# A change to a kernel

A Trainium2 kernel in raw Bass. Each change is traced through the code before it is run; then its result is given, and at the end why.

## The inputs

From the reference program:

~~~python
kernel_name = 'mk_conv_seq_d4_conv_nchw256_r2_3ae6a3'
~~~

The reference program's inputs, by name, type and shape:

~~~text
x: float32 [4, 128, 96, 96]
L0_conv_mag_w: float32 [128, 128]
L0_conv_mag_b: float32 [128]
L0_conv_phase_w: float32 [256, 256]
L0_conv_phase_b: float32 [256]
L0_conv_mag_gamma: float32 [128]
L0_conv_mag_beta: float32 [128]
L0_conv_mag_mean: float32 [128]
L0_conv_mag_var: float32 [128]
L0_conv_phase_gamma: float32 [256]
L0_conv_phase_beta: float32 [256]
L0_conv_phase_mean: float32 [256]
L0_conv_phase_var: float32 [256]
L0_conv_alpha: float32 [1]
L1_conv_cv1_w: float32 [64, 128]
L1_conv_cv1_b: float32 [64]
L1_conv_scale_w: float32 [1, 64, 1, 1]
L1_conv_in_proj_w: float32 [128, 64]
L1_conv_conv_w: float32 [64, 1, 3, 3]
L1_conv_conv_b: float32 [64]
L1_conv_x_proj_w: float32 [4, 10, 64]
L1_conv_dt_w: float32 [4, 64, 8]
L1_conv_dt_b: float32 [4, 64]
L1_conv_A_logs: float32 [256, 1]
L1_conv_Ds: float32 [256]
L1_conv_ln_g: float32 [64]
L1_conv_ln_b: float32 [64]
L1_conv_out_proj_w: float32 [64, 64]
L1_conv_cv2_w: float32 [128, 64]
L1_conv_cv2_b: float32 [128]
L2_conv_cpe1_w: float32 [128, 1, 3, 3]
L2_conv_cpe1_b: float32 [128]
L2_conv_n1_g: float32 [128]
L2_conv_n1_b: float32 [128]
L2_conv_inproj_w: float32 [128, 128]
L2_conv_inproj_b: float32 [128]
L2_conv_actproj_w: float32 [128, 128]
L2_conv_actproj_b: float32 [128]
L2_conv_dwc_w: float32 [128, 1, 3, 3]
L2_conv_dwc_b: float32 [128]
L2_conv_qk_w: float32 [128, 256]
L2_conv_qk_b: float32 [256]
L2_conv_lepe_w: float32 [128, 1, 3, 3]
L2_conv_lepe_b: float32 [128]
L2_conv_outproj_w: float32 [128, 128]
L2_conv_outproj_b: float32 [128]
L2_conv_cpe2_w: float32 [128, 1, 3, 3]
L2_conv_cpe2_b: float32 [128]
L2_conv_n2_g: float32 [128]
L2_conv_n2_b: float32 [128]
L2_conv_fc1_w: float32 [128, 512]
L2_conv_fc1_b: float32 [512]
L2_conv_fc2_w: float32 [512, 128]
L2_conv_fc2_b: float32 [128]
L3_conv_weight: float32 [128, 128, 3, 3]
~~~

## The kernel

This version passes the check below. Parts that the changes do not touch are left out, as marked.

~~~python
from contextlib import ExitStack
import numpy as np
import concourse.bass as bass
from concourse import mybir
F32 = mybir.dt.float32
BF16 = mybir.dt.bfloat16
ACT = mybir.ActivationFunctionType
ALU = mybir.AluOpType
ds = bass.ds
P = 128
CM = 64
ROWS = 8
HALF = ROWS // 2
# ... lines 14 to 22 left out
HOST_COLS = ["mag_b", "mag_gamma", "mag_beta", "mag_mean", "mag_var", "ph_b", "ph_gamma", "ph_beta", "ph_mean", "ph_var",
             "alpha", "l1_dtb0", "l1_dtb1", "l1_A0", "l1_A1", "l1_gb", "l1_scale", "l1_cb", "l1_cv1b", "cv2_b",
             "cpe1_b", "n1_g", "n1_b", "in_b", "act_b", "dwc_b", "q_b", "lepe_b", "out_b", "cpe2_b", "n2_g", "n2_b",
             "fc2_b", "fc1_b", "taps", "l1taps", "l1_D"]
CHIP_COLS = ["fc1_o", "mag_s", "mag_o", "mag_ns", "mag_no", "ph_s", "ph_o", "ph_ns", "ph_no", "nalpha", "xz_b",
             "in_o", "act_o", "q_b1", "q_nb", "w3_s", "spare", "zero", "one", "eps", "tiny", "Dsum", "root", "root2"]
def tap_column(tap):
    return 3 * (tap[0] + 1) + tap[1] + 1
def pipelined(eng, count, stages):
    deepest = max(lag for lag, _ in stages)
    def step(t, parity, whole):
        for lag, stage in stages:
            if whole or 0 <= t - lag < count:
                stage(t - lag, (parity - lag) % 2)
    start = min(deepest + 1, count)
    pairs = (count - 1 - start) // 2
    for t in range(start):
        step(t, t % 2, False)
    if pairs >= 2:
        with eng.Fori(0, pairs, 1) as k:
            for u in range(2):
                step(2 * k + (start + u), (start + u) % 2, True)
        start += 2 * pairs
    for t in range(start, count + deepest):
        step(t, t % 2, False)
# ... lines 48 to 65 left out
def overlapped(eng, count, runs):
    def blocks(t):
        return [[t - start - lag for lag, _ in stages] for start, stages in runs]
    def active(t):
        found = []
        for n, bs in enumerate(blocks(t)):
            if any(0 <= b < count for b in bs):
                if not all(1 <= b <= count - 2 for b in bs):
                    return None
                found.append(n)
        return found
    stop = max(start + max(lag for lag, _ in stages) for start, stages in runs) + count
    t = 0
    while t < stop:
        inside, pairs = active(t), 0
        while inside and t + 2 * pairs + 1 < stop and active(t + 2 * pairs) == inside == active(t + 2 * pairs + 1):
            pairs += 1
        if pairs >= 2:
            with eng.Fori(0, pairs, 1) as k:
                for u in range(2):
                    for n in inside:
                        start, stages = runs[n]
                        for lag, stage in stages:
                            stage(2 * k + (t + u - start - lag), (t + u - start - lag) % 2)
            t += 2 * pairs
            continue
        for bs, (start, stages) in zip(blocks(t), runs):
            for b, (lag, stage) in zip(bs, stages):
                if 0 <= b < count:
                    stage(b, b % 2)
        t += 1
def build(nc, t, out):
    B, _, S, _ = t["x"].shape
    NB = S // ROWS
    N = S * S
    BLK = ROWS * S
    HC = HALF * S
    SP = S + 2
    NT = BLK // P
    REGION = max(SP * SP, 25 * BLK // 2)
    QUARTER = BLK // 4
    GROUP = HALF * SP
    REP = 4 * GROUP
    scratch = {c: nc.dram_tensor("scratch_" + c, [P, SP * SP], F32).ap() for c in ("cpe1", "dwc", "lepe")}
    def done(i, b):
        return i * NB + (b + (1 + CREDIT))
# ... lines 112 to 116 left out
    with ctx:
# ... lines 118 to 124 left out
        bu_flat = psum[:, 4:6, :].rearrange("p a c -> p (a c)")[:, 0:BLK]
        def rows_of(ap):
            return ap.rearrange("p a (r w) -> p a r w", w=S)
        R = [sb(f"region{k}", [P, REGION]) for k in range(4)]
        def padded(k):
            return R[k][:, 0:SP * SP].rearrange("p (h w) -> p h w", w=SP)
        def flat(k, b):
            return R[k][:, ds(BLK * b, BLK)]
        def prow(k, b, dh=0, dw=0, rows=ROWS, skip=0):
            return padded(k)[:, ds(ROWS * b + (1 + dh + skip), rows), 1 + dw:1 + dw + S]
        work = sb("work", [P, 6 * BLK + 2 * REP])
        def tile(n):
            return work[:, n * BLK:(n + 1) * BLK]
        def region_tile(k, n):
            return R[k][:, n * BLK:(n + 1) * BLK]
# ... lines 140 to 162 left out
        convs = ("cpe1", "dwc", "lepe", "cpe2")
        diag = {c: [mat(f"{c}_{n}") for n in range(9 - CHAIN)] for c in convs if c == "cpe2"}
# ... lines 165 to 174 left out
        def sided(i, conv, b, taps):
            return i * (6 * NB) + (b * 2 + (convs.index(conv) * 2 * NB + taps))
        def termed(i, b):
            return i * NB + (b + 1)
        groups = {"fc1_b": 4, "taps": 36, "l1taps": 6, "l1_D": 4, "fc1_o": 4}
# ... lines 180 to 187 left out
        def tap_weight(conv, tap):
            return col("taps", 9 * convs.index(conv) + tap_column(tap))
# ... lines 190 to 199 left out
        def signal(name, owner):
            s = sem(name)
            block_signals.append((s, owner))
            return s
# ... lines 204 to 243 left out
        e2_act = signal("e2_act", "a")
        e2_conv = signal("e2_conv", "p")
        e2_sum = signal("e2_sum", "v")
        e2_v = signal("e2_v", "a")
        f1_stage = signal("f1_stage", "a")
        f1_mm = signal("f1_mm", "p")
        f1_bias = signal("f1_bias", "v")
        f1_min = signal("f1_min", "a")
        f1_exp = signal("f1_exp", "a")
        f1_vT = signal("f1_vT", "a")
        f1_k = signal("f1_k", "v")
        f1_kc = signal("f1_kc", "v")
        f1_ks = signal("f1_ks", "v")
        f1_kv = signal("f1_kv", "p")
        f1_ksum = signal("f1_ksum", "g")
        f1_sum_begun = sem("f1_sum_begun")
        f1_tab = [sem(f"f1_tab{n}") for n in range(2)]
        image_begun = sem("image_begun")
        kv_pe = sem("kv_pe")
        kv_vec = sem("kv_vec")
        f2_q = signal("f2_q", "p")
        f2_min = signal("f2_min", "a")
        f2_exp = signal("f2_exp", "a")
        f2_phi = signal("f2_phi", "v")
        f2_qc = signal("f2_qc", "g")
        f2_qs = signal("f2_qs", "g")
        f2_den = signal("f2_den", "p")
        f2_log = signal("f2_log", "a")
        f2_z = signal("f2_z", "a")
        f2_num = signal("f2_num", "p")
        f2_phiz = signal("f2_phiz", "v")
# ... lines 275 to 281 stand in the diff
        v_stored = sem("v_stored")
        x_stored = [sem(f"x_stored{n}") for n in range(2)]
        x_shifted = [sem(f"x_shifted{n}") for n in range(2)]
        ti_stored = [sem(f"ti_stored{n}") for n in range(2)]
        ti_shifted = [sem(f"ti_shifted{n}") for n in range(2)]
        shift_begun = sem("shift_begun")
        rows_seen = sem("rows_seen")
        side_taps = sem("side_taps")
        v_shifted = [sem(f"v_shifted{n}") for n in range(2)]
        g_fc1 = signal("g_fc1", "p")
        g_gelu = signal("g_gelu", "a")
        g_fc2 = signal("g_fc2", "p")
        g_x3 = signal("g_x3", "v")
        g_tap7 = signal("g_tap7", "v")
        g_t = signal("g_t", "v")
        g_yc = signal("g_yc", "p")
        g_sq = signal("g_sq", "a")
        g_var = signal("g_var", "p")
        g_log = signal("g_log", "a")
        g_rstd = signal("g_rstd", "a")
        g_tn = signal("g_tn", "v")
        g_sign = signal("g_sign", "a")
        h_mm = signal("h_mm", "p")
        h_scale = signal("h_scale", "a")
        h_store = [sem(f"h_store{n}") for n in range(2)]
        borders = sem("borders")
        term_done = {n: sem(f"term_done{n}") for n in TERM_TAPS}
        tap_done = [sem(f"tap_done{n}") for n in range(CHAIN)]
        l0_steps = sem("l0_steps")
        l0_join = sem("l0_join")
        setup_steps = sem("setup_steps")
# ... lines 313 to 319 left out
        def all_done(eng, i, *signals):
            eng.wait_ge(ready, 1)
            for s in signals:
                k = 4 if s is g_fc1 or s is g_gelu else 1
                eng.wait_ge(s, i * (NB * k) + (NB + CREDIT) * k)
# ... lines 325 to 357 left out
        for conv in shifted:
            for q in range(4):
                c0 = at["taps"] + 9 * convs.index(conv) + 6 * (q % 2)
# ... lines 361 to 377 left out
        def is_first(b):
            return isinstance(b, int) and b == 0
        def following(b):
            return b if isinstance(b, int) and b == NB - 1 else b + 1
        def kcs(p):
            return R[3][:, (2 + 2 * p) * BLK:(4 + 2 * p) * BLK].rearrange("p (n c) -> p n c", n=NT)
# ... lines 384 to 390 left out
        def signs():
            return R[0][:, :].bitcast(BF16)[:, SP * SP:2 * SP * SP].rearrange("p (h w) -> p h w", w=SP)
        def pad_rows(k, b, parts, up=0):
            return padded(k)[parts, ds(ROWS * b + (1 - up), ROWS), 1:1 + S].rearrange("p (a r) w -> p a r w", a=2)
# ... lines 395 to 397 left out
        def shifted_rows(p):
            return work[:, 6 * BLK + p * REP:6 * BLK + (p + 1) * REP]
# ... lines 400 to 406 left out
        high = [R[2][:, 5 * BLK + p * 9 * S:5 * BLK + (p + 1) * 9 * S].rearrange("p (r w) -> p r w", w=S)
# ... lines 408 to 421 left out
        def _(sp):
# ... lines 423 to 430 left out
            def load_x(i):
                def stage(b, p):
# ... lines 433 to 437 left out
                    sp.dma_start(x_tile[p], t["x"][ds(i, 1), :, ds(ROWS * b, ROWS), :]
                                 .rearrange("a c h w -> (a c) (h w)")).then_inc(x_in[p], 16)
                return stage
            def store(i):
                def stage(b, p):
                    sp.wait_ge(h_scale, done(i, b))
                    sp.dma_start(out[ds(i, 1), :, ds(ROWS * b, ROWS), :].rearrange("a c h w -> (a c) (h w)"),
                                 tile(p)).then_inc(h_store[p], 16)
                return stage
            def middle(i):
                def load_tok_table(b, p):
                    if is_first(b):
                        sp.wait_ge(e2_sum, done(i, (8 * BLK - 1) // SP // ROWS + 1))
# ... lines 451 to 455 left out
                def stored_rows(b):
                    return ds(ROWS * SP * b, (ROWS + 2 if isinstance(b, int) and b == NB - 1 else ROWS) * SP)
                def fetch_shifted(conv, b, p, landed_sem):
                    for q in range(4):
                        rows = scratch[conv][:, ds(ROWS * SP * b + 2 * SP * q, GROUP)]
# ... lines 461 to 478 left out
                def store_ti(b, p):
                    stored_before(ti_stored, b, p)
                    if is_first(b):
# ... lines 482 to 485 left out
                def load_ti_shifted(b, p):
                    rows_landed(ti_stored, b, p)
                    if is_first(b):
# ... lines 489 to 495 left out
                def load_shifted(b, p):
                    if is_first(b):
# ... lines 498 to 500 left out
                    if is_first(b):
# ... lines 502 to 504 left out
                def load_ch_table(b, p):
                    sp.wait_ge(f2_qc, done(i, b - 2))
                    sp.wait_ge(f2_qs, done(i, b - 2))
                    sp.dma_start(R[3][:, 2 * p * BLK:(2 * p + 2) * BLK],
                                 t["tab_ch"][ds(b, 1), :, :].rearrange("a p n -> (a p) n")).then_inc(f2_tab[p], 16)
                pipelined(sp, NB, [(3, load_x_shifted), (0, store_x)])
                pipelined(sp, NB, [(3, load_ti_shifted), (0, store_ti)])
                for b in range(2):
                    load_tok_table(b, b)
                pipelined(sp, NB, [(0, store_v)])
                pipelined(sp, NB - 2, [(0, lambda b, p: load_tok_table(b + 2, p))])
                for b in range(2):
                    load_shifted(b, b)
                all_done(sp, i, f1_kv)
                for b in range(2):
                    load_ch_table(b, b)
                pipelined(sp, NB - 2, [(0, lambda b, p: load_ch_table(b + 2, p)), (0, lambda b, p: load_shifted(b + 2, p))])
            pipelined(sp, NB, [(0, load_x(0))])
            with sp.Fori(0, B - 1, 1) as i:
                middle(i)
                pipelined(sp, NB, [(0, load_x(i + 1)), (1, store(i))])
            middle(B - 1)
            pipelined(sp, NB, [(0, store(B - 1))])
# ... lines 528 to 530 left out
        def _(g):
            credit(g, "g")
            g.wait_ge(ready, 1)
            def middle(i):
                def clear_frame(image, last=1):
                    g.memset(image[:, 0:1, :], 0.0)
                    g.memset(image[:, SP - last:SP, :], 0.0)
                    g.memset(image[:, 1:SP - last, 0:1], 0.0)
                    g.memset(image[:, 1:SP - last, SP - 1:SP], 0.0).then_inc(borders, 1)
                all_done(g, i - 1, *G_ALL)
# ... lines 541 to 547 left out
                pipelined(g, NB, [(1, first_sum)])
                all_done(g, i - 1, h_mm)
                g.sem_inc(image_begun, 1)
                clear_frame(padded(0))
                def du(sweep, b, p):
# ... lines 553 to 555 left out
                    g.tensor_tensor(tile(2 + p), tile(p), flat(2, sweep_block(sweep, b)), ALU.mult).then_inc(c["du"], 1)
                def add_y(sweep, b, p):
# ... lines 558 to 560 left out
                    y = flat(3, sweep_block(sweep, b))
                    g.wait_ge(c["hc"], done(i, b))
                    g.tensor_tensor(y, y, tile(4 + p), ALU.add).then_inc(c["y"], 1)
                chained(g, NB, [(2, add_y), (0, du)])
                def gate(b, p):
                    g.wait_ge(d_norm, done(i, b))
                    g.tensor_tensor(flat(1, b)[0:CM], tile(2 + p)[CM:P], flat(1, b)[CM:P], ALU.mult).then_inc(d_gate, 1)
                pipelined(g, NB, [(0, gate)])
                def add_term(conv, n):
                    def stage(b, p):
                        g.wait_ge(term_done[n], termed(i, b))
                        g.wait_ge(tap_done[n - 1], tapped(i, b))
                        g.tensor_tensor(chain_tile(conv, n, p), chain_tile(conv, n - 1, p), chain_tile(conv, n, p),
                                        ALU.add).then_inc(tap_done[n], 1)
                    return stage
                all_done(g, i, d_mm)
                clear_frame(padded(3))
                clear_frame(padded(1))
                def ksum(b, p):
                    g.wait_ge(ready, 1)
                    g.wait_ge(f1_k, done(i, b))
                    if isinstance(b, int) and b == 0:
                        g.wait_ge(e2_sum, done(i, NB - 1))
                        g.tensor_copy(region_tile(3, 10), tile(p)).then_inc(f1_ksum, 1)
                    else:
                        g.wait_ge(f1_ksum, done(i, b - 1))
                        g.tensor_tensor(region_tile(3, 10), region_tile(3, 10), tile(p), ALU.add).then_inc(f1_ksum, 1)
                pipelined(g, NB, [(3, ksum)])
                def turned(b, p):
                    g.wait_ge(f2_phiz, done(i, b))
                    g.wait_ge(f2_tab[p], landed(i, b, p))
# ... lines 592 to 603 stand in the diff
                middle(i)
        @block.scalar
        def _(a):
            credit(a, "a")
            a.wait_ge(setup_loaded, 16 * len(loads))
            a.wait_ge(setup_vec, 2)
            a.activation(col("root"), col("mag_var"), ACT.Sqrt, bias=col("eps"))
            a.activation(col("root2"), col("ph_var"), ACT.Sqrt, bias=col("eps"))
            a.activation(w3[:, :], w3_T, ACT.Sign)
            a.activation(w3_nat, w3_nat, ACT.Abs, accum_out=col("w3_s"))
            a.activation(col("l1_A0"), col("l1_A0"), ACT.Exp)
            a.activation(col("l1_A1"), col("l1_A1"), ACT.Exp).then_inc(setup_act, 1)
            a.wait_ge(ready, 1)
            def relus(i):
                def stage(b, p):
                    a.wait_ge(l0_mm, done(i, b))
                    a.wait_ge(l0_out, done(i, b - 2))
                    low = psum[:, 2, 0:QUARTER]
                    a.activation(low_pos[p], low, ACT.Relu, bias=col("mag_o"), scale=col("mag_s"))
                    a.activation(low_neg[p], low, ACT.Relu, bias=col("mag_no"), scale=col("mag_ns"))
                    a.activation(halves(hs_pos[p]), pair(0), ACT.Relu, bias=col("ph_o"), scale=col("ph_s"))
                    a.activation(halves(hs_neg[p]), pair(0), ACT.Relu, bias=col("ph_no"), scale=col("ph_ns"))\
                        .then_inc(l0_relu, 1)
                return stage
            def silu_z(i):
                def stage(b, p):
                    if is_first(b):
                        a.wait_ge(borders, i * 5 + 1)
                    a.wait_ge(a_mm, done(i, b))
                    for half, up in ((slice(0, CM), 0), (slice(CM, P), 1)):
                        a.activation(pad_rows(3, b, half, up=up), rows_of(pair(3))[0:CM], ACT.Identity,
                                     bias=col("xz_b", rows=slice(0, CM)))
                    a.activation(halves(flat(1, b)[CM:P]), pair(3)[CM:P], ACT.Silu, bias=col("xz_b", rows=slice(CM, P)))\
# ... lines 637 to 644 left out
            def conv_run(i):
                def silu_u(b, p):
                    a.wait_ge(b_mm, done(i, b))
                    a.activation(halves(flat(2, b)[0:CM]), pair(2 * p)[0:CM], ACT.Silu, bias=col("l1_cb", rows=slice(0, CM)))
                    turned = R[2][CM:P, 0:N].rearrange("p (w h) -> p h w", h=S)[:, ds(ROWS * b, ROWS), :]
                    a.activation(turned.rearrange("p (a r) w -> p a r w", a=2), rows_of(pair(2 * p))[CM:P], ACT.Silu,
# ... lines 651 to 660 left out
            def middle(i, following_runs):
# ... lines 662 to 672 left out
                def decay(sweep, b, p):
                    c = c_sets[sweep]
                    a.wait_ge(c["step"], done(i, b))
                    if sweep == 0 or is_first(b) or (isinstance(b, int) and b == 1):
# ... lines 677 to 682 left out
                def turned(b, p):
                    a.wait_ge(d_yc, done(i, b - 2))
                    y = R[3][CM:P, 0:N].rearrange("p (w h) -> p h w", h=S)[:, ds(ROWS * b, ROWS), :]
# ... lines 686 to 696 left out
                all_done(a, i, c_sets[1]["y"])
                norm_run = [(0, turned), (2, root), (1, squares)]
# ... lines 699 to 704 left out
                def terms(conv, k, lag, rows, used):
                    def free(b):
                        a.wait_ge(tap_done[1], tapped(i, b - 2))
                        a.wait_ge(rows, done(i, following(b)))
                    return [(lag, first_tap(conv, k, lambda p: chain_tile(conv, 0, p), free))] +\
                        [(lag, term(conv, n, k, used)) for n in TERM_TAPS]
# ... lines 711 to 719 left out
                def squares(b, p):
                    if is_first(b):
# ... lines 722 to 738 left out
                def silu_act(b, p):
                    a.wait_ge(e2_mm, done(i, b))
                    a.activation(halves(flat(2, b)), pair(2), ACT.Silu, bias=col("act_o")).then_inc(e2_act, 1)
# ... lines 742 to 744 left out
                def dwc_centre(b, p):
                    if is_first(b):
# ... lines 747 to 753 left out
                    a.wait_ge(e2_v, done(i, b))
                    a.wait_ge(f1_mm, done(i, b - 2))
                    a.activation(by_row(region_tile(3, p)), prow(0, b), ACT.Copy).then_inc(f1_stage, 1)
                def key_exp(b, p):
                    kin = token_psum(p)
                    if isinstance(b, int) and b < 2:
                        a.wait_ge(e2_v, done(i, NB - 2 + b))
                    a.wait_ge(f1_bias, done(i, b))
                    a.wait_ge(f1_k, done(i, b - 2))
                    a.activation(tile(2 + p), tile(p), ACT.Relu, scale=-1.0).then_inc(f1_min, 1)
                    a.wait_ge(f1_min, done(i, b))
                    a.activation(tile(2 + p), tile(2 + p), ACT.Exp, scale=-1.0).then_inc(f1_exp, 1)
                    a.wait_ge(f1_kv, done(i, b - 2))
                    a.activation(by_tile(tile(4 + p)), kin[:, :, P:2 * P], ACT.Copy).then_inc(f1_vT, 1)
                overlapped(a, NB, [(0, norm_run), (NB + 1, cpe1_run), (2 * NB + 4, dwc_run),
                                   (3 * NB + 7, [(0, stage), (2, key_exp)])])
                def query_exp(b, p):
                    a.wait_ge(f2_q, done(i, b))
                    a.wait_ge(f2_phi, done(i, b - 2))
                    a.activation(halves(region_tile(3, 8 + p)), pair(0), ACT.Relu, scale=-1.0, bias=col("q_nb"))\
                        .then_inc(f2_min, 1)
                    a.wait_ge(f2_min, done(i, b))
                    a.activation(region_tile(3, 8 + p), region_tile(3, 8 + p), ACT.Exp, scale=-1.0).then_inc(f2_exp, 1)
                def reciprocal(b, p):
                    a.wait_ge(f2_den, done(i, b))
                    a.activation(pair(2), pair(2), ACT.Ln, bias=col("tiny")).then_inc(f2_log, 1)
                    a.wait_ge(f2_log, done(i, b))
                    a.activation(pair(2), pair(2), ACT.Exp, scale=-1.0).then_inc(f2_z, 1)
                all_done(a, i, f1_kv)
                a.preload_act_table_set("natural_log_exp_and_others")
                def lepe_centre(b, p):
# ... lines 785 to 791 stand in the diff
                    a.activation(halves(tile(2 + p)), pair(2), ACT.Square).then_inc(g_sq, 1)
                def g_root(b, p):
                    a.preload_act_table_set("natural_log_exp_and_others")
                    a.wait_ge(g_var, done(i, b))
                    a.activation(halves(tile(2 + p)), pair(6), ACT.Ln, bias=col("eps")).then_inc(g_log, 1)
                    a.wait_ge(g_log, done(i, b))
                    a.activation(tile(2 + p), tile(2 + p), ACT.Exp, scale=-0.5).then_inc(g_rstd, 1)
                def gelu(j):
                    def stage(b, p):
                        a.wait_ge(g_fc1, steps(i, b, 4, 4 * CREDIT + j + 1))
                        a.activation(halves(tile(4 + j)), pair(0), ACT.Gelu, bias=col("fc1_o", j)).then_inc(g_gelu, 1)
                    return stage
                def sign(b, p):
# ... lines 805 to 815 stand in the diff
                           (16 + NB, conv_run(i + 1))])
            middle(B - 1, [])
            pipelined(a, NB, [(0, scale_out(B - 1, lambda p: 5 * p))])
        @block.tensor
        def _(pe):
            credit(pe, "p")
            pe.wait_ge(setup_vec, 3)
            pe.wait_ge(setup_loaded, 16 * len(loads))
            pe.wait_ge(late_loaded, 16 * len(late_loads))
            pe.matmul(psum[:, 0, 0:128], cv1, rhs_l1, start=True, stop=True)
            pe.matmul(psum[:, 0, 256:384], opj2, cv2Ts, start=True, stop=True)
            pe.matmul(psum[:, 0, 384:512], ones_row, kb_row, start=True, stop=True)
            for k in range(4):
                pe.matmul(psum[:, 1, P * (k // 2):P * (k // 2) + P], xp_r[:, P * k:P * (k + 1)], dt_r[:, P * k:P * (k + 1)],
                          start=(k % 2 == 0), stop=(k % 2 == 1))
            for k in range(4):
                pe.matmul(psum[:, 2, P * k:P * (k + 1)], bc_r[:, P * k:P * (k + 1)], half_ones, start=True, stop=True)
            pe.matmul(psum[:, 3, 0:1], rhs_l1, col("l1_cv1b", rows=slice(0, CM)), start=True, stop=True)
            pe.matmul(psum[:, 3, 2:3], raw_in, col("n1_b"), start=True, stop=True)
            pe.matmul(psum[:, 3, 3:4], raw_act, col("n1_b"), start=True, stop=True)
            for j in range(4):
                last = pe.matmul(psum[:, 3, 4 + j:5 + j], raw_fc1[:, P * j:P * (j + 1)], col("n2_b"), start=True, stop=True)
            last.then_inc(setup_pe, 1)
            pe.wait_ge(ready, 1)
            def product(bank, terms):
                for s in range(2):
                    for n, (weights, moving) in enumerate(terms):
                        last = pe.matmul(psum[:, bank + s, 0:HC], weights[:, :], moving(s),
                                         start=(n == 0), stop=(n == len(terms) - 1))
                return last
            def flat_rows(k, b):
                return lambda s: R[k][:, ds(BLK * b + HC * s, HC)]
# ... lines 848 to 851 left out
            def shifted_taps(conv, bank, p, fresh):
                rows = shifted_rows(p).rearrange("p (j r w) -> p j r w", j=4, w=SP)
# ... lines 854 to 875 left out
            def l3(i, bank, lag):
                def stage(b, p):
                    if is_first(b):
# ... lines 879 to 882 left out
                    for s in range(2):
                        for n, (dh, dw) in enumerate(TAPS):
                            k = tap_column((dh, dw))
                            last = pe.matmul(psum[:, bank(p) + s, 0:HC], w3[:, P * k:P * (k + 1)],
                                             signs()[:, ds(ROWS * b + (1 + dh + HALF * s), HALF), 1 + dw:1 + dw + S],
# ... lines 888 to 899 left out
            def middle(i, following_runs):
# ... lines 901 to 903 left out
                def bc(sweep, b, p):
                    c = c_sets[sweep]
                    scanned(pe, i, sweep, "h", b, 1)
                    whole = flat(2, sweep_block(sweep, b))
                    pe.matmul(bu_flat[:, 0:BANK], w_B[sweep][:, :], whole[:, 0:BANK], start=True, stop=True)
                    pe.matmul(bu_flat[:, BANK:BLK], w_B[sweep][:, :], whole[:, BANK:BLK], start=True, stop=True)\
# ... lines 910 to 912 left out
                all_done(pe, i, b_act)
# ... lines 914 to 928 left out
                def convolve(b, p):
                    if is_first(b):
# ... lines 931 to 939 left out
                def var(b, p):
                    if is_first(b):
# ... lines 942 to 945 left out
                cpe1_run = [(3, centre), (4, var), (1, convolve)]
# ... lines 947 to 971 left out
                def kv_sum(b, p):
                    if is_first(b):
# ... lines 974 to 978 left out
                    turned = kcs(p).rearrange("p n (w c) -> p n w c", w=2)
                    for n in range(NT):
                        first = isinstance(b, int) and b == 0 and n == 0
                        final = isinstance(b, int) and b == NB - 1 and n == NT - 1
                        for j in range(4):
                            last = pe.matmul(psum[32 * j:32 * j + 32, 6, 0:2 * 32],
                                             tile(4 + p)[:, P * n + 32 * j:P * n + 32 * j + 32],
                                             turned[:, n, :, 32 * j:32 * j + 32], start=first, stop=final)
                    last.then_inc(f1_kv, 1)
                overlapped(pe, NB, [(0, norm_run), (NB + 1, cpe1_run), (2 * NB + 4, dwc_run),
# ... lines 989 to 992 left out
                def later_query(b, p):
                    if not is_first(b):
# ... lines 995 to 997 left out
                turned = region_tile(3, 5)
                pe.wait_ge(kv_vec, i * 4 + 1)
                pe.wait_ge(f1_ksum, done(i, NB - 1))
                pe.matmul(psum[:, 7, 0:P], acc[:, 0:P], ident[:, :], start=True, stop=True)
                pe.matmul(psum[:, 7, P:2 * P], acc[:, P:2 * P], ident[:, :], start=True, stop=True)
                for n in range(NT):
                    last = pe.matmul(psum[:, 6, 300:301], region_tile(3, 10)[:, P * n:P * (n + 1)], col("one"),
                                     start=(n == 0), stop=(n == NT - 1))
                last.then_inc(kv_pe, 1)
                pe.wait_ge(kv_vec, i * 4 + 2)
                pe.matmul(psum[:, 2, 0:P], ident[:, :], turned[:, 0:P], start=True, stop=False)
                pe.matmul(psum[:, 2, 0:P], rotT[:, :], turned[:, P:2 * P], start=False, stop=True).then_inc(kv_pe, 1)
                pe.wait_ge(kv_vec, i * 4 + 3)
                pe.matmul(psum[:, 3, 0:P], rot[:, :], kv[:, :], start=True, stop=True).then_inc(kv_pe, 1)
                pe.wait_ge(kv_vec, i * 4 + 4)
                def denominator(b, p):
                    pe.wait_ge(f2_phi, done(i, b))
                    pe.wait_ge(f2_phiz, done(i, b - 1))
                    product(2, [(kmean, static(tile(p)))]).then_inc(f2_den, 1)
                def attend(b, p):
                    pe.wait_ge(f2_qc, done(i, b))
                    pe.wait_ge(f2_qs, done(i, b))
                    pe.wait_ge(f2_lepe, done(i, b - 1))
                    for s in range(2):
                        pe.matmul(psum[:, 4 + s, 0:HC], kv[:, :], static(region_tile(3, 4 + p))(s), start=True, stop=False)
                        last = pe.matmul(psum[:, 4 + s, 0:HC], kv_rot[:, :], static(region_tile(3, 6 + p))(s), start=False,
                                         stop=False)
                    last.then_inc(f2_num, 1)
                def convolve(b, p):
                    pe.wait_ge(v_shifted[p], i * (32 * NB) + (b * 32 + (64 - 32 * p)))
                    pe.sem_inc(shift_begun, 1)
                    shifted_taps("lepe", 4, p, False).then_inc(f2_conv, 1)
                def project(b, p):
# ... lines 1031 to 1042 stand in the diff
                def up(j):
                    def stage(b, p):
                        if j == 0:
                            pe.wait_ge(g_tn, done(i, b))
                        pe.wait_ge(g_gelu, steps(i, b, 4, 4 * CREDIT + j))
                        product(0, [(fc1[:, P * j:P * (j + 1)], flat_rows(2, b))]).then_inc(g_fc1, 1)
                    return stage
                def down(j):
                    def stage(b, p):
                        if j == 0:
                            pe.wait_ge(g_x3, done(i, b - 1))
                        pe.wait_ge(g_gelu, steps(i, b, 4, 4 * CREDIT + j + 1))
                        for s in range(2):
                            last = pe.matmul(psum[:, 4 + s, 0:HC], fc2[:, P * j:P * (j + 1)], static(tile(4 + j))(s),
                                             start=(j == 0), stop=(j == 3))
                        if j == 3:
                            last.then_inc(g_fc2, 1)
# ... lines 1060 to 1066 stand in the diff
            middle(B - 1, [])
            pipelined(pe, NB, [(0, l3(B - 1, lambda p: 5 * p, 2))])
        @block.vector
        def _(v):
            credit(v, "v")
            count = [0]
            def link(ins):
                count[0] += 1
                ins.then_inc(setup_steps, 1)
                v.wait_ge(setup_steps, count[0])
            v.memset(xp_r, 0.0)
            v.memset(dt_r, 0.0)
            link(v.memset(bc_r, 0.0))
            v.memset(ones_row, 1.0).then_inc(setup_vec, 1)
            v.wait_ge(setup_loaded, 16 * len(loads))
            v.memset(col("zero"), 0.0)
            v.memset(col("one"), 1.0)
            v.memset(col("tiny"), 1e-6)
            link(v.memset(col("eps"), EPS))
            v.memset(col("spare"), 0.0).then_inc(setup_vec, 1)
            link(v.tensor_scalar(cv2Ts, cv2T, col("l1_scale", rows=slice(0, CM)), None, ALU.mult))
            v.memset(col("spare"), 0.0).then_inc(setup_vec, 1)
            v.wait_ge(setup_act, 1)
            for name, root_name in (("mag", "root"), ("ph", "root2")):
                link(v.reciprocal(col(root_name), col(root_name)))
                link(v.tensor_tensor(col(name + "_s"), col(name + "_gamma"), col(root_name), ALU.mult))
                link(v.tensor_tensor(col(name + "_o"), col(name + "_b"), col(name + "_mean"), ALU.subtract))
                link(v.tensor_tensor(col(name + "_o"), col(name + "_o"), col(name + "_s"), ALU.mult))
                link(v.tensor_tensor(col(name + "_o"), col(name + "_o"), col(name + "_beta"), ALU.add))
                link(v.tensor_scalar(col(name + "_ns"), col(name + "_s"), -1.0, None, ALU.mult))
                link(v.tensor_scalar(col(name + "_no"), col(name + "_o"), -1.0, None, ALU.mult))
# ... lines 1098 to 1103 left out
            for conv in ("cpe1", "cpe2"):
                v.tensor_scalar(tap_weight(conv, (0, 0)), tap_weight(conv, (0, 0)), 1.0, None, ALU.add)
            link(v.reduce_sum(col("Dsum"), cols[:, at["l1_D"]:at["l1_D"] + 4], mybir.AxisListType.X))
            for conv in convs:
                if conv in shifted:
                    continue
                for d, tap in zip(diag[conv], TAPS[CHAIN:]):
                    v.tensor_scalar(d[:, :], ident[:, :], tap_weight(conv, tap), None, ALU.mult)
# ... lines 1112 to 1138 left out
            def begin(i, over):
                def split(b, p):
# ... lines 1141 to 1154 left out
                    v.tensor_tensor(high[p][:, 1:1 + ROWS, :].rearrange("p (r e) w -> p r e w", e=2),
                                    xr.rearrange("p (r e) w -> p r e w", e=2),
                                    wrows.unsqueeze(2).broadcast_to((P, HALF, 2, S)), ALU.subtract)
                    v.tensor_tensor(high[p][:, 0, :], xr[:, ROWS - 1, :], wrows[:, HALF - 1, :], ALU.subtract)\
# ... lines 1159 to 1189 left out
            def middle(i, following_runs):
# ... lines 1191 to 1200 left out
                def scan(sweep, b, p):
                    c = c_sets[sweep]
                    edge = BLK - 1 if sweep == 0 else 0
                    v.wait_ge(c["bu"], done(i, b))
                    v.wait_ge(c["decay"], done(i, b))
                    start = col("zero") if is_first(b) else tile(7 - p)[:, edge:edge + 1]
# ... lines 1207 to 1209 left out
                def outputs(sweep, b, p):
# ... lines 1211 to 1213 left out
                    y = flat(3, b) if sweep == 0 else tile(4 + p)
                    v.tensor_tensor(halves(y), halves(tile(6 + p)), pair(6), ALU.mult).then_inc(c["hc"], 1)
                chained(v, NB, [(3, input_term), (3, scan), (3, outputs), (1, step_size)])
                def rows(b, p):
                    if is_first(b):
                        all_done(v, i, c_sets[1]["y"])
                    v.wait_ge(d_yc, done(i, b - 2))
                    v.scalar_tensor_tensor(out=tile(4 + p)[0:CM], in0=flat(2, b)[0:CM], scalar=col("Dsum", rows=slice(0, CM)),
                                           in1=flat(3, b)[0:CM], op0=ALU.mult, op1=ALU.add).then_inc(d_rows, 1)
# ... lines 1223 to 1234 left out
                def add_taps(b, p):
# ... lines 1236 to 1239 left out
                def normalise(b, p):
                    v.wait_ge(e1["rstd"], done(i, b))
                    v.tensor_tensor(halves(flat(2, b)), halves(tile(2 + p)), pair(2 + 2 * p), ALU.mult)\
# ... lines 1243 to 1253 left out
                left = side_tap("cpe1", 0, 0, 1, e1["centre"])
                right = side_tap("cpe1", 0, 0, 2, e1["centre"])
                cpe1_run = [(5, normalise), (2, add_taps), (1, left), (1, right)]
# ... lines 1257 to 1260 left out
                def add_taps(b, p):
# ... lines 1262 to 1266 left out
                left = side_tap("dwc", 3, 0, 1, e2_centre)
                right = side_tap("dwc", 3, 0, 2, e2_centre)
                dwc_run = [(6, left), (6, right), (0, ti), (6, add_taps)]
# ... lines 1270 to 1276 left out
                def key_phi(b, p):
                    v.wait_ge(f1_exp, done(i, b))
                    v.scalar_tensor_tensor(out=tile(p), in0=tile(p), scalar=1.0, in1=tile(2 + p), op0=ALU.add,
                                           op1=ALU.max).then_inc(f1_k, 1)
                def key_turned(b, p):
                    v.wait_ge(f1_k, done(i, b))
                    v.wait_ge(f1_tab[p], landed(i, b, p))
                    v.wait_ge(f1_kv, done(i, b - 2))
                    for which, given in enumerate((f1_kc, f1_ks)):
                        v.tensor_tensor(by_pairs(kcs(p)[:, :, P * which:P * (which + 1)]), by_pairs(by_tile(tile(p))),
                                        tok_table(p, which), ALU.mult).then_inc(given, 1)
                overlapped(v, NB, [(0, norm_run), (NB + 1, cpe1_run), (2 * NB + 4, dwc_run),
                                   (3 * NB + 7, [(3, key_phi), (2, key_in), (3, key_turned)])])
                all_done(v, i, f1_kv)
                heads = headmask[:, :].rearrange("p (j c) -> p j c", j=4)
                for which in range(2):
                    compact = psum[:, 6, 32 * which:32 * which + 32].unsqueeze(1).broadcast_to((P, 4, 32))
                    last = v.tensor_tensor(region_tile(3, 4)[:, P * which:P * (which + 1)].rearrange("p (j c) -> p j c", j=4),
                                           compact, heads, ALU.mult)
                last.then_inc(kv_vec, 1)
                v.wait_ge(kv_pe, i * 3 + 1)
                v.tensor_copy(region_tile(3, 5)[:, 0:2 * P], psum[:, 7, 0:2 * P])
                v.tensor_scalar(kmean[:, :], headmask[:, :], psum[:, 6, 300:301], 1.0 / N, ALU.mult, ALU.mult)\
                    .then_inc(kv_vec, 1)
                v.wait_ge(kv_pe, i * 3 + 2)
                v.scalar_tensor_tensor(out=kv[:, :], in0=psum[:, 2, 0:P], scalar=1.0 / N, in1=headmask[:, :],
                                       op0=ALU.mult, op1=ALU.mult).then_inc(kv_vec, 1)
                v.wait_ge(kv_pe, i * 3 + 3)
                v.tensor_copy(kv_rot[:, :], psum[:, 3, 0:P]).then_inc(kv_vec, 1)
                def add_taps(b, p):
                    v.wait_ge(side_taps, sided(i, "lepe", b, 2))
# ... lines 1308 to 1313 stand in the diff
                    v.scalar_tensor_tensor(out=halves(tile(p)), in0=pair(0), scalar=col("q_b1"),
                                           in1=halves(region_tile(3, 8 + p)), op0=ALU.add, op1=ALU.max).then_inc(f2_phi, 1)
                def weigh(b, p):
                    v.wait_ge(f2_z, done(i, b))
                    v.tensor_tensor(halves(tile(p)), halves(tile(p)), pair(2), ALU.mult).then_inc(f2_phiz, 1)
                def residual2(b, p):
                    v.wait_ge(f2_out, done(i, b))
                    for s in range(2):
                        x = prow(1, b, rows=HALF, skip=HALF * s)
                        last = v.scalar_tensor_tensor(out=x, in0=pair(6)[:, s].rearrange("p (r w) -> p r w", w=S),
                                                      scalar=col("out_b"), in1=x, op0=ALU.add, op1=ALU.add)
# ... lines 1325 to 1331 stand in the diff
                    v.scalar_tensor_tensor(out=acc, in0=prow(1, b, *TAPS[7]), scalar=tap_weight("cpe2", TAPS[7]), in1=acc,
                                           op0=ALU.mult, op1=ALU.add).then_inc(g_tap7, 1)
                def tap_8(b, p):
                    v.wait_ge(g_tap7, done(i, b))
                    v.scalar_tensor_tensor(out=by_row(flat(3, b)), in0=prow(1, b, *TAPS[8]),
                                           scalar=tap_weight("cpe2", TAPS[8]), in1=by_row(chain_tile("cpe2", 2, p)),
                                           op0=ALU.mult, op1=ALU.add).then_inc(g_t, 1)
                def g_normalise(b, p):
                    v.wait_ge(g_rstd, done(i, b))
                    v.tensor_tensor(halves(flat(2, b)), halves(tile(2 + p)), pair(2), ALU.mult).then_inc(g_tn, 1)
                def x3(b, p):
                    v.wait_ge(g_fc2, done(i, b))
# ... lines 1344 to 1352 stand in the diff
            middle(B - 1, [])
def constants(S):
    f = np.float32
    c, d = np.arange(P)[:, None], np.arange(P)[None, :]
    eye = (c == d).astype(f)
    same_half = (c % CM == d % CM).astype(f)
    cen64 = same_half - f(1 / CM)
    rot = np.zeros((P, P), f)
    rot[0::2, 1::2][np.arange(P // 2), np.arange(P // 2)] = -1
    rot[1::2, 0::2][np.arange(P // 2), np.arange(P // 2)] = 1
    half = np.zeros((2, P), f)
    half[0, :CM], half[1, CM:] = 1, 1
    out = {"c_ident": eye, "c_cen128": eye - f(1 / P), "c_avg128": np.full((P, P), 1 / P, f),
           "c_headmask": (c // (P // HEADS) == d // (P // HEADS)).astype(f), "c_rot": rot, "c_rotT": rot.T.copy(),
           "c_cen64": cen64, "c_e2": same_half, "c_half": half}
    k = P // 4
    theta = f(1) / (f(10000.0) ** (np.arange(k, dtype=f) / f(k))).astype(f)
    at = (np.arange(S, dtype=f)[:, None] * theta).astype(f)
    ang = np.concatenate([np.broadcast_to(at[:, None, :], (S, S, k)), np.broadcast_to(at[None, :, :], (S, S, k))], -1)
    nb, blk = S // ROWS, ROWS * S
    ang = ang.reshape(nb, blk, 2 * k)
    cs = np.stack([np.cos(ang), np.sin(ang)]).astype(f)
    tok = cs.reshape(2, nb, blk // P, P, 2 * k).transpose(1, 3, 0, 2, 4).reshape(nb, P, blk)
    ch = np.repeat(cs, 2, axis=3).transpose(1, 3, 0, 2).reshape(nb, P, 2 * blk)
    out["tab_tok"], out["tab_ch"] = np.ascontiguousarray(tok), np.ascontiguousarray(ch)
    return out
def layout(x):
    g = {k: np.asarray(v) for k, v in x.items()}
    l0 = {k[8:]: v for k, v in g.items() if k.startswith("L0_conv_")}
    l1 = {k[8:]: v for k, v in g.items() if k.startswith("L1_conv_")}
    l2 = {k[8:]: v for k, v in g.items() if k.startswith("L2_conv_")}
# ... lines 1384 to 1398 left out
    columns = {
# ... lines 1400 to 1409 left out
        "taps": np.concatenate([l2[c + "_w"].reshape(P, 9) for c in ("cpe1", "dwc", "lepe", "cpe2")], axis=1),
# ... lines 1411 to 1427 left out
~~~

## The check

Each version is built for the chip and then run in the instruction-level simulator with its race detector on. The run must end, and the outputs must be finite and agree with the reference within bounds. A version can fail by a data race, a semaphore race, a deadlock, NaN or inf, wrong values, a read of memory that it has not written, or a refusal by the build. The simulator fills memory that was never written with NaN and refuses most reads of bytes that still belong to an earlier tile.

## Change 1, to the kernel above

~~~diff
--- before.py
+++ after.py
@@ -275,7 +275,7 @@
         f2_centre = signal("f2_centre", "a")
         f2_conv = signal("f2_conv", "p")
         f2_lepe = signal("f2_lepe", "v")
-        f2_ta = signal("f2_ta", "g")
+        f2_ta = signal("f2_ta", "v")
         f2_out = signal("f2_out", "p")
         f2_t2 = signal("f2_t2", "v")
         f2_tab = [sem(f"f2_tab{n}") for n in range(2)]
@@ -592,12 +592,8 @@
                     g.wait_ge(f2_num, done(i, b - 2))
                     g.tensor_tensor(region_tile(3, 4 + p), tile(p), region_tile(3, 2 * p), ALU.mult).then_inc(f2_qc, 1)
                     g.tensor_tensor(region_tile(3, 6 + p), tile(p), region_tile(3, 2 * p + 1), ALU.mult).then_inc(f2_qs, 1)
-                def ta(b, p):
-                    g.wait_ge(f2_lepe, done(i, b))
-                    g.tensor_tensor(tile(2 + p), tile(2 + p), flat(2, b), ALU.mult).then_inc(f2_ta, 1)
-                pipelined(g, NB, [(3, ta), (1, turned)])
                 taps = [add_term("cpe2", tap) for tap in TERM_TAPS]
-                pipelined(g, NB, [(0, tap) for tap in taps])
+                overlapped(g, NB, [(0, [(1, turned)]), (NB, [(0, tap) for tap in taps])])
                 all_done(g, i, g_t)
                 clear_frame(signs())
             with g.Fori(0, B, 1) as i:
@@ -785,7 +781,7 @@
                     a.wait_ge(f2_lepe, done(i, b - 2))
                     a.activation(by_row(tile(4 + p)), prow(0, b), ACT.Identity, scale=tap_weight("lepe", TAPS[0]),
                                  bias=col("lepe_b")).then_inc(f2_centre, 1)
-                pipelined(a, NB, [(0, query_exp), (1, reciprocal), (1, lepe_centre)])
+                attention = [(0, query_exp), (1, reciprocal), (1, lepe_centre)]
                 def g_squares(b, p):
                     a.wait_ge(g_yc, done(i, b))
                     a.wait_ge(g_tn, done(i, b - 2))
@@ -805,11 +801,15 @@
                     a.wait_ge(g_x3, done(i, b))
                     a.activation(signs()[:, ds(ROWS * b + 1, ROWS), 1:1 + S],
                                  flat(3, b).rearrange("p (r w) -> p r w", w=S), ACT.Sign).then_inc(g_sign, 1)
-                all_done(a, i, f2_lepe, f2_ta)
-                tap, first, second = terms("cpe2", 1, 0, f2_t2, g_t)
+                centre_tap, first, second = terms("cpe2", 1, 0, f2_t2, g_t)
+                def cpe2_centre(b, p):
+                    if is_first(b):
+                        a.wait_ge(f2_lepe, done(i, ((6 * BLK - 1) // SP - 1) // ROWS))
+                    centre_tap[1](b, p)
+                tap = (0, cpe2_centre)
                 mlp = [(4, gelu(0)), tap, (6, sign), (4, gelu(1)), first, second, (4, gelu(2)), (3, g_root),
                        (4, gelu(3)), (2, g_squares)]
-                overlapped(a, NB, [(0, mlp)] + following_runs)
+                overlapped(a, NB, [(0, attention), (NB, mlp)] + [(NB + start, run) for start, run in following_runs])
             overlapped(a, NB, [(0, [(3, silu_z(0)), (0, relus(0))]), (NB, conv_run(0))])
             with a.Fori(0, B - 1, 1) as i:
                 middle(i, [(16, [(3, silu_z(i + 1)), (0, relus(i + 1)), (0, scale_out(i, lambda p: 5))]),
@@ -1031,12 +1031,14 @@
                     pe.wait_ge(f2_ta, done(i, b))
                     pe.wait_ge(f2_t2, done(i, b - 1))
                     product(6, [(w_out, static(tile(2 + p)))]).then_inc(f2_out, 1)
-                pipelined(pe, NB, [(0, later_query), (1, denominator), (2, attend), (3, project), (2, convolve)])
+                attention = [(0, later_query), (1, denominator), (2, attend), (3, project), (2, convolve)]
                 def g_centre(b, p):
                     pe.wait_ge(g_t, done(i, b))
                     pe.wait_ge(g_tn, done(i, b - 1))
                     product(2, [(cen128, flat_rows(3, b))]).then_inc(g_yc, 1)
                 def g_variance(b, p):
+                    if is_first(b):
+                        pe.wait_ge(f2_t2, done(i, NB - 1))
                     pe.wait_ge(g_sq, done(i, b))
                     pe.wait_ge(g_log, done(i, b - 1))
                     product(6, [(avg128, static(tile(2 + p)))]).then_inc(g_var, 1)
@@ -1060,7 +1062,7 @@
                     return stage
                 mlp = [(4, up(0)), (5, down(3)), (4, up(1)), (4, down(0)), (4, up(2)), (4, down(1)),
                        (3, g_variance), (4, up(3)), (4, down(2)), (2, g_centre)]
-                overlapped(pe, NB, [(0, mlp)] + following_runs)
+                overlapped(pe, NB, [(0, attention), (NB, mlp)] + [(NB + start, run) for start, run in following_runs])
             overlapped(pe, NB, [(0, [(3, xz(0)), (0, l0(0))]), (NB, conv_run(0))])
             with pe.Fori(0, B - 1, 1) as i:
                 middle(i, [(16, [(3, xz(i + 1)), (0, l0(i + 1)), (0, l3(i, lambda p: 5, 1))]), (16 + NB, conv_run(i + 1))])
@@ -1308,6 +1310,9 @@
                     v.wait_ge(f2_conv, done(i, b))
                     v.wait_ge(f2_out, done(i, b - 2))
                     v.tensor_tensor(halves(tile(2 + p)), halves(tile(4 + p)), pair(4), ALU.add).then_inc(f2_lepe, 1)
+                def gate_taps(b, p):
+                    v.wait_ge(f2_lepe, done(i, b))
+                    v.tensor_tensor(tile(2 + p), tile(2 + p), flat(2, b), ALU.mult).then_inc(f2_ta, 1)
                 def query_phi(b, p):
                     v.wait_ge(f2_exp, done(i, b))
                     v.wait_ge(f2_qs, done(i, b - 2))
@@ -1325,7 +1330,7 @@
                     last.then_inc(f2_t2, 1)
                 left = side_tap("lepe", 0, 4, 1, f2_centre)
                 right = side_tap("lepe", 0, 4, 2, f2_centre)
-                pipelined(v, NB, [(2, left), (2, right), (0, query_phi), (1, weigh), (3, residual2), (2, add_taps)])
+                attention = [(2, left), (2, right), (0, query_phi), (1, weigh), (3, residual2), (2, add_taps), (2, gate_taps)]
                 def tap_7(b, p):
                     acc = by_row(chain_tile("cpe2", 2, p))
                     v.wait_ge(tap_done[-1], tapped(i, b))
@@ -1344,9 +1349,8 @@
                     v.scalar_tensor_tensor(out=halves(flat(3, b)), in0=pair(4), scalar=col("fc2_b"),
                                            in1=halves(flat(3, b)), op0=ALU.add, op1=ALU.add).then_inc(g_x3, 1)
                 taps = [chain_tap(v, i, "cpe2", tap, 1, lambda p: chain_tile("cpe2", 2, p)) for tap in VECTOR_TAPS]
-                mlp = [(1, taps[0]), (1, taps[1]), (5, x3), (1, taps[2]), (1, taps[3]), (1, tap_7), (1, tap_8),
-                       (3, g_normalise)]
-                overlapped(v, NB, [(0, mlp)] + following_runs)
+                mlp = [(3, g_normalise), (5, x3), (1, taps[0]), (1, taps[1]), (1, taps[2]), (1, taps[3]), (1, tap_7), (1, tap_8)]
+                overlapped(v, NB, [(0, attention), (NB, mlp)] + [(NB + start, run) for start, run in following_runs])
             overlapped(v, NB, [(0, begin(0, False)), (NB, conv_run(0))])
             with v.Fori(0, B - 1, 1) as i:
                 middle(i, [(16, begin(i + 1, True)), (16 + NB, conv_run(i + 1))])
~~~

### Trace

1. The hunks in order.
   - `f2_ta` changes owner from "g" to "v".
   - GpSimd: stage `ta` (tile(2+p) times flat(2,b)) goes. `turned` and the cpe2 `add_term` stages share one `overlapped`, with starts 0 and NB.
   - Scalar: the attention pipeline becomes a list. `all_done(a, i, f2_lepe, f2_ta)` goes, and `cpe2_centre` waits on `f2_lepe` at one block. The runs start at 0, NB and NB+start.
   - Tensor: attention becomes a list, and `g_variance` gains a first-block wait on `f2_t2` at NB-1 (banks 6, 7). The same `overlapped` form is used.
   - Vector: `gate_taps` is added at lag 2 (tile(2+p), flat(2,b), `f2_ta`). Attention becomes a list. The `mlp` list is reordered: `g_normalise` and `x3` now stand before the six tap stages, with `g_normalise` first.

2. Owner of `f2_ta`. The increment is now `.then_inc(f2_ta, 1)` in `gate_taps` on Vector, and the signal is registered under "v". `credit(v, "v")` serves that owner, so the credit and the increments come from the same engine. The body of `credit` is left out. PE `project` waits `f2_ta` at done(i,b). The count per image stays NB. The name closes consistently.

3. `gate_taps` reads tile(2+p), which `add_taps` wrote one stage earlier on the same engine. The Trainium skill's Vector page says program order alone does not make such a read safe. `v.wait_ge(f2_lepe, done(i, b))` supplies the semaphore. Both inputs are full-height SBUF tiles starting at partition 0, so the operands are legal. The next write of tile(2+p) by `add_taps` b+2 waits `f2_out` done(i,b), and `f2_out` follows `f2_ta`. Closed.

4. GpSimd. At t=NB the order is `turned`(NB-1), then `add_term`(0). Does `tap_8`(0) overwrite R[3] tile 0 while a table is being read? `tap_8` waits `g_tap7`, `tap_7` waits `tap_done[-1]`, and that chain passes through GpSimd's `add_term`(0). Each core takes its instructions in order, and completion needs all eight, so `turned`(NB-1) is behind it. Tiles 4 to 7 of R[3] are written by `tap_8`(4) and later, after Vector has waited `f2_out` at NB-1 in `residual2`, and `attend` precedes that. Closed.

5. Scalar chain tiles. The new wait's `6 * BLK` suggests that the cpe2 chain tiles occupy six tiles of R[0]; the definition is left out. With S=96 as a trial size, BLK is 768, SP is 98, and the last word 4607 lies in row 47. (47-1)//8 = 5, and lepe block 6 starts reading at row 49, word 4802. The wait for block 5 covers the overlap at that size. At t=NB, `cpe2_centre`(0) also waits `f2_t2` at block 1, already produced by attention. No cycle there.

6. PSUM at the join, on PE. `project`(NB-1) runs at t=NB+2, before `g_centre`(0) in that same step. Banks 2 and 3 were last read by `weigh`(NB-1), Vector step NB. `g_centre`(0) waits `g_t`, from Vector step NB+1. Banks 6 and 7 were last read by `residual2`(NB-1), and the new wait in `g_variance` covers it. Banks 0, 1, 4 and 5 are taken at NB+4, after `g_tn`(0) from Vector step NB+3. `g_squares`(0) writes tile 2 after `g_yc`(0), behind `project`(NB-2) on PE, where matmuls complete in order. Closed.

7. The reordered Vector `mlp`. Let u be t-NB, the step of the mlp run. Vector at step u now does `g_normalise`(u-3), then `x3`(u-5), then the taps of u-1. Previously `x3` preceded `g_normalise`. Does anything that `g_normalise`(u-3) needs depend on `x3`(u-5)?
   - `g_normalise`(b) has `v.wait_ge(g_rstd, done(i, b))`.
   - `g_rstd`(b) comes from Scalar's `g_root`, which has `a.wait_ge(g_var, done(i, b))`, lag 3.
   - `g_var`(b) comes from PE's `g_variance`, lag 3. PE's step order is up(0), down(3) lag 5, up(1), down(0) lag 4, up(2), down(1), `g_variance`, and so on.
   - `down(0)` at block b has `pe.wait_ge(g_x3, done(i, b - 1))`, that is block u-5 at step u.

8. By hand.
   - u=3: Vector waits `g_rstd`(0). PE's `g_variance`(0) has no lag-4 stage before it, so it passes.
   - u=4: Vector runs `g_normalise`(1) and no x3. PE runs down(0) for block 0, which waits `g_x3` at done(i,-1), the previous image or the credit. It passes, then `g_variance`(1).
   - u=5: PE runs up(0)(1), down(3)(0) giving `g_fc2`(0), up(1)(1), then down(0)(1), which waits `g_x3` at done(i,0) = i*NB + 1 + CREDIT. Vector is at `g_normalise`(2), waiting `g_rstd` at done(i,2). `x3`(0) stands behind it.
   - Scalar at u=5 stops at gelu(2)(1), since up(2)(1) is behind down(0)(1) on PE. `g_root`(2) is behind that, and it also needs `g_var`(2), which PE issues after down(0)(1).

9. Can the cycle be escaped? `done` adds CREDIT+1 to the block, so the initial credit covers only negative blocks; block 0 of image 0 needs a real x3. `x3` is the only printed increment of `g_x3`. `overlapped` emits stages in list order, both unrolled and inside `Fori`. The engine streams are in order: PE's reorder window moves weight loads, not matmuls past a waiting matmul. Under the old order, `x3`(0) waited only `g_fc2`(0), from down(3)(0), which precedes down(0)(1) on PE. So the old order had no such loop and the new one does.

10. Weighing. The attention/mlp overlap holds at the places traced. The Vector reorder gives a certain cycle in the first image at u=5: Vector `g_normalise`(2) → Scalar `g_root`(2) → PE `g_variance`(2) → PE down(0)(1) → Vector `x3`(0) → Vector `g_normalise`(2). It holds on every schedule. No race was found ahead of it, though omitted lines leave a small doubt. The forecast is a hang.

Verdict before the run: it deadlocks (chance of passing: 3 in 100).

### Result

The version deadlocked.

~~~text
DeadlockException: Deadlock detected!
simulate(): machine quiescent with 17 timeline(s) still parked — deadlock:
  core 0 I-13550: parked on SemWait { wait: SyncWait { sync_type: semaphore, id: 236, ant_name: Some("g_rstd"), wait_mode: sem_ge_reg, wait_value: None, wait_reg: Some("DVE_tmp_12136") }, receive_overhead_ns: 7 }
  core 0 I-15684: parked on SemWait { wait: SyncWait { sync_type: semaphore, id: 226, ant_name: Some("g_fc1"), wait_mode: sem_ge_reg, wait_value: None, wait_reg: Some("SP_tmp_756") }, receive_overhead_ns: 0 }
  core 0 I-15781: parked on SemWait { wait: SyncWait { sync_type: semaphore, id: 244, ant_name: Some("term_done1"), wait_mode: sem_ge_reg, wait_value: None, wait_reg: Some("Pool_tmp_1934") }, receive_overhead_ns: 8 }
  core 0 I-3249: parked on SemWait { wait: SyncWait { sync_type: semaphore, id: 226, ant_name: Some("g_fc1"), wait_mode: sem_ge_reg, wait_value: None, wait_reg: Some("Activation_tmp_3246") }, receive_overhead_ns: 8 }
[cut]
~~~

## Trying a fix

Steps 7 to 10 of the trace found this. The DVE wait on `g_rstd` is `g_normalise`, the Activation wait on `g_fc1` is a `gelu` stage, and the Pool wait on `term_done1` follows from it. The reordered Vector `mlp` line is at fault; the message is cut.

~~~diff
--- before.py
+++ after.py
@@ -1350,5 +1350,5 @@
                                            in1=halves(flat(3, b)), op0=ALU.add, op1=ALU.add).then_inc(g_x3, 1)
                 taps = [chain_tap(v, i, "cpe2", tap, 1, lambda p: chain_tile("cpe2", 2, p)) for tap in VECTOR_TAPS]
-                mlp = [(3, g_normalise), (5, x3), (1, taps[0]), (1, taps[1]), (1, taps[2]), (1, taps[3]), (1, tap_7), (1, tap_8)]
+                mlp = [(5, x3), (3, g_normalise), (1, taps[0]), (1, taps[1]), (1, taps[2]), (1, taps[3]), (1, tap_7), (1, tap_8)]
                 overlapped(v, NB, [(0, attention), (NB, mlp)] + [(NB + start, run) for start, run in following_runs])
             overlapped(v, NB, [(0, begin(0, False)), (NB, conv_run(0))])
~~~

At u=5 `x3`(0) needs only `g_fc2`(0), from `down(3)` ahead of `down(0)` on PE. It then releases `down(0)`(1), `g_variance`(2), `g_root`(2) and `g_normalise`(2). The taps stay behind both, and Scalar's and PE's steps before them need only taps of earlier steps. No count or space changes. The remaining risk is a race at the attention join or in left-out lines, which the hang hid. Chance of passing: 85 in 100.

The patched version passed the check.

The run confirms that the hang is gone and that no second fault shows in the simulator; the patched version was not run on a chip. The patch cures the fault by swapping two list entries. It adds no wait, and `g_normalise` still stands before the taps, so no part of the change is given up except its order against `x3`. The forecast's words on which taps Scalar needs rest partly on the left-out bodies of `first_tap` and `term`.

## Why change 1 failed

The rule comes from the code: each engine's stream is in order, and `overlapped` emits the stages of a step in list order. A stage whose signal another engine needs first may not stand behind a wait that rests on that engine's later work, directly or, as here, through a third engine. Before the change, `(5, x3)` stood ahead of `(3, g_normalise)`.

A chip would hang too: the Trainium skill's page on debugging hangs names unsatisfiable semaphore waits as a cause.

The trace in hindsight. The forecast was right, by the real cause. Steps 7 to 9 decided it: the one Vector reorder, the hand run to step 5 of the mlp run, and the check that credit covers only negative blocks.

Step 5 rested on the left-out `chain_tile` and a trial S of 96; step 2 left the body of `credit` unread. The patched version keeps the attention overlap, `gate_taps`, `cpe2_centre` and the `g_variance` wait, and passes. That supports those steps together, in the simulator only; no run tested one of them alone.

To carry over. When stages of a software pipeline are reordered within one engine's list, run one full step across all engines with the lags filled in, and check that no stage's wait depends, through the other engines, on the signal of a stage that now stands behind it in the same stream.
